# A change to a kernel

A Trainium2 kernel in raw Bass. Each change is traced through the code before it is run; then its result is given, and at the end why.

## The inputs

The reference program's inputs, by name, type and shape:

~~~text
x: float32 [3125, 64]
src: int32 [100000]
dst: int32 [100000]
edge_attr_64: float32 [100000, 64]
L0_gnn_Wq: float32 [64, 256]
L0_gnn_Wk: float32 [64, 256]
L0_gnn_Wv: float32 [64, 256]
L0_gnn_Wo: float32 [256, 64]
L0_gnn_gamma: float32 [64]
L0_gnn_beta: float32 [64]
L1_gnn_W0: float32 [3, 64, 64]
L1_gnn_b0: float32 [64]
L1_gnn_W1: float32 [3, 64, 64]
L1_gnn_b1: float32 [64]
L2_gnn_W1: float32 [64, 128]
L2_gnn_b1: float32 [128]
L2_gnn_ln_g: float32 [128]
L2_gnn_ln_b: float32 [128]
L2_gnn_W2: float32 [128, 64]
L2_gnn_b2: float32 [64]
L2_gnn_eps: float32 [1]
L3_gnn_fc_w: float32 [64, 64]
L3_gnn_attn_w: float32 [1, 128]
~~~

## The kernel

This version passes the check below. Parts that the changes do not touch are left out, as marked.

~~~python
from contextlib import ExitStack
import numpy as np
import concourse.bass as bass
import concourse.mybir as mybir
F32 = mybir.dt.float32
BF16 = mybir.dt.bfloat16
I32 = mybir.dt.int32
I16 = mybir.dt.int16
ALU = mybir.AluOpType
ACT = mybir.ActivationFunctionType
AX = mybir.AxisListType
P = 128
# ... lines 13 to 16 left out
NB = -(-N // P)
NP = NB * P
# ... lines 19 to 23 left out
W = 40
# ... lines 25 to 30 left out
Q = 4
# ... lines 32 to 41 left out
C2 = 40
CE = E // C2
TC = CE // TP
HALF = TC // 2
# ... lines 46 to 80 left out
class Own:
    def __init__(self, eng, sem, base=0):
        self.eng, self.sem, self.base, self.n = eng, sem, base, 0
    def did(self, ins):
        ins.then_inc(self.sem, 1)
        self.n += 1
        return self.n
    def settle(self, step=None):
        self.eng.wait_ge(self.sem, self.base + (step or self.n))
# ... lines 90 to 110 left out
def front(nc, I, S, sb, sem):
# ... lines 112 to 179 left out
    q = {n: sem("f_" + n) for n in (
# ... lines 181 to 186 left out
    S.clears = 1 + NB
    upto = lambda b: LATE + b * (C2 - LATE) // NB
    with nc.Block() as block:
        @block.sync
        def _(sp):
            sp.dma_start(src.rearrange("p (c t) -> p c t", t=TC), I["src"].rearrange("(c p t) -> p c t", p=TP, t=TC)).then_inc(q["src"], 16)
            sp.wait_ge(q["pads"], 3)
            for raw, to, done in ((I["src"], srcT, q["srcT"]), (I["dst"], dstT, q["dstT"])):
                cut = (TB - 1) * P * TP
                sp.dma_start(to[:, 0:TB - 1, :], raw[0:cut].rearrange("(c r e) -> r c e", r=P, e=TP)).then_inc(done, 16)
                sp.dma_start(to[0:TL, TB - 1, :], raw[cut:E].rearrange("(r e) -> r e", e=TP)).then_inc(done, 16)
# ... lines 198 to 253 left out
        def _(v):
# ... lines 255 to 266 left out
            own.did(v.tensor_copy(S.identb[:, :], S.ident[:, :]))
# ... lines 268 to 424 left out
        def _(act):
            def clear(c0, c1):
                act.dma_start(S.sorted[c0 * SLOTS:c1 * SLOTS, :].rearrange("(c p r) w -> p c (r w)", p=P, r=SLOTS // P),
                              zrow.unsqueeze(1).to_broadcast([P, c1 - c0, ZL])).then_inc(S.cleared, 16)
            act.wait_ge(q["zero"], 1)
            for n, k in enumerate((2, 4, 3, 0)):
                act.wait_ge(q["turned"], n + 1)
                for c0, c1, bank in ((0, 4, 4), (4, TB, 5)):
                    g0, g1 = c0 * P // T, min(c1 * P // T, G)
                    to = edges[0:TP, g0:g1, k, :] if k != 4 else edges.bitcast(I32)[0:TP, g0:g1, k, :]
                    act.copy(to, S.bank[bank + 2 * (n % 2)][0:TP, 0:(g1 - g0) * T].rearrange("p (g t) -> p g t", t=T)).then_inc(q["brought"], 1)
# ... lines 436 to 449 left out
            def kept(b0, b1):
                act.wait_ge(q["rt"], b1)
                for half in range(2):
                    for k in range(2):
                        act.dma_start(S.rt[half * D:(half + 1) * D, k:H:2, PAD + b0 * P:PAD + b1 * P],
# ... lines 455 to 562 left out
def bring_half(nc, I, S, sp, c, hf):
    part = slice(hf * HALF, (hf + 1) * HALF)
    by_edge = "(p t) f -> p t f"
    sp.dma_start(S.load[0:TP, hf, :, 0:D], I["edge_attr_64"][bass.ds(c * CE, CE), :].rearrange(by_edge, t=TC)[:, part, :]
                 ).then_inc(S.landed[hf], 16)
    with nc.allow_non_contiguous_dma(reason="two node numbers behind each row of features"):
        sp.dma_start(S.load[0:TP, hf, :, D:D + 2], S.pairs[bass.ds(c * CE, CE), :].rearrange(by_edge, t=TC)[:, part, :]
                     ).then_inc(S.landed[hf], 16)
    sp.dma_start(S.to[:, hf, :], S.pos[:, bass.ds(c * TC + hf * HALF, HALF)]).then_inc(S.landed[hf], 16)
def attend(nc, I, S, sb, sem):
# ... lines 573 to 591 left out
    q = {n: sem("a_" + n) for n in (
        "rwin0", "rwin1", "zero", "spot_free",
        "lo", "squares", "lo_free", "hot", "hot_free", "turned", "moved", "scores", "scores_free", "soft", "expo", "ao", "ao_free", "carrier",
        "edges_free", "counted", "count_free", "u", "u_free", "zeros", "proj", "proj_free", "own")}
    landed, got = ([sem(f"a_{n}{s}") for s in range(Q)] for n in ("edges", "got"))
    STEPS = 8
    half = NB * NP // 2
    third1, third2 = 32000, 64000
    SEEN = OFF[-1] + SUB
# ... lines 601 to 607 left out
    with nc.Block() as block:
        @block.sync
        def _(sp):
            n = quads_of(sp)
            def begin(i, s):
                g = sp.value_load(S.items[bass.ds(i, 1), 0:1], min_val=0, max_val=G - 1)
                sp.wait_ge(q["spot_free"], i + 1)
                sp.dma_start(spot[:, s, :], S.items[bass.ds(i, 1), :].to_broadcast([P, 2])).then_inc(landed[s], 16)
                sp.wait_ge(q["lo"], i + 1)
                sp.wait_ge(q["edges_free"], i + 1)
                sp.dma_start(edges[0:TP, s, :, :], S.edges[:, bass.ds(g, 1)].rearrange("p g k t -> p (g k) t")).then_inc(landed[s], 16)
            with sp.Fori(0, n) as j:
# ... lines 620 to 624 left out
            sp.dma_start(S.sorted[bass.ds(r + OVB, P), :], S.zrow[0:ROW].unsqueeze(0).to_broadcast([P, ROW])).then_inc(S.tail, 16)
            sp.wait_ge(S.padded, 1)
            for hf in range(2):
                bring_half(nc, I, S, sp, 0, hf)
        @block.gpsimd
        def _(g):
            g.memset(S.load[:, :, :, :], 0.0).then_inc(S.padded, 1)
# ... lines 632 to 636 left out
            g.memset(S.Apad[:, third2:2 * half].bitcast(F32), 0.0).then_inc(q["zero"], 1)
            with g.Fori(0, quads_of(g)) as j:
                for s in range(Q):
                    i = j * Q + s
                    g.wait_ge(landed[s], j * 32 + 32)
                    g.wait_ge(q["ao_free"], i + 1)
                    g.sem_inc(q["carrier"], 1)
                    for t in range(T):
                        g.indirect_dma_start(out=hsrc[:, s, t, :], out_offset=None, in_=S.h0[:, :],
                                             in_offset=bass.IndirectOffsetOnAxis(ap=edges.bitcast(I32)[:, s, 4, t:t + 1], axis=0)
                                             ).then_inc(got[s], 16)
        @block.vector
        def _(v):
# ... lines 650 to 659 left out
            v.memset(S.Apad[:, 2 * half:2 * half + PAD], 0.0).then_inc(q["zero"], 1)
            v.wait_ge(q["zero"], 5)
            def place(own, s, seen):
                v.wait_ge(landed[s], seen)
# ... lines 664 to 666 left out
            with v.Fori(0, quads_of(v)) as j:
                for s in range(Q):
# ... lines 669 to 674 left out
                    def add_counts(k):
                        w = W // 2 if k == 0 else SEEN - W // 2
                        part = S.Apad[:, 0:NB * NP].rearrange("p (b n) -> p b n", b=NB)[:, :, bass.ds(b + k * (W // 2), w)]
# ... lines 678 to 714 left out
                    if odd:
                        v.wait_ge(q["proj"], pair + 2)
                        own.step(v.tensor_tensor(S.hpw[:, bass.ds(before, SEEN)], S.hpw[:, bass.ds(before, SEEN)],
                                                 S.ps[0:D, 3584:3584 + SEEN], ALU.add))
                        v.tensor_tensor(S.hpw[:, bass.ds(b0, SEEN)], S.hpw[:, bass.ds(b0, SEEN)],
# ... lines 720 to 724 left out
            v.tensor_tensor(S.hpw[:, bass.ds(b, SEEN)], S.hpw[:, bass.ds(b, SEEN)], S.ps[0:D, 3584:3584 + SEEN], ALU.add)
        @block.scalar
        def _(act):
# ... lines 728 to 738 left out
            def window(s, seen):
                act.wait_ge(landed[s], seen)
                act.sem_inc(q["carrier"], 1)
                b = act.value_load(spot[0:1, s, 1:2], min_val=0, max_val=LASTB)
                act.dma_start(rwin[:, s % 2, :, :], S.rt[:, :, bass.ds(b, W)]).then_inc(q[f"rwin{s % 2}"], 16)
            def rows(n, s, seen):
                act.wait_ge(landed[s], seen)
# ... lines 746 to 753 left out
            with act.Fori(0, quads_of(act)) as j:
# ... lines 755 to 769 left out
        def _(pe):
# ... lines 771 to 787 left out
            def project(pair, c):
                pe.wait_ge(q["u_free"], pair * 2 + c + 1)
                pe.wait_ge(q["proj_free"], pair + 1)
                pe.sem_inc(q["carrier"], 1)
                to = S.ps[0:D, 3584:3584 + c * W].rearrange("d (s w) -> d s w", s=c)[:, :, 0:SEEN]
                for h in range(H):
                    mm = pe.matmul(to, S.Mo[:, h * D:(h + 1) * D], U[:, 0:c, h * W:h * W + SEEN],
# ... lines 795 to 804 left out
            with pe.Fori(0, n) as j:
# ... lines 806 to 834 left out
                    pe.sem_inc(q["lo_free"], 1)
                    pe.sem_inc(q["counted"], 1)
                    if odd:
                        project(pair, 2)
            weigh(n * Q, Q - 1)
            project(n * (Q // 2), 1)
def split3(nc, own, src, parts):
    v = nc.vector
    own.step(v.tensor_copy(parts[:, :, 0, :], src))
    own.step(v.tensor_tensor(src, src, parts[:, :, 0, :], ALU.subtract))
    own.step(v.tensor_copy(parts[:, :, 1, :], src))
    own.step(v.tensor_tensor(parts[:, :, 2, :], src, parts[:, :, 1, :], ALU.subtract))
TAKE = 2
AHEAD = 2
def take_back(S, sp, r, rows):
    counts = S.A.rearrange("p (b k n) -> p b k n", b=NB, k=2)
    sp.dma_start(counts[:, r:r + rows], S.counts[r:r + rows].rearrange("b k p n -> p b k n")).then_inc(S.back[r // TAKE], 16)
def spread(nc, I, S, sb, sem):
    f3 = [P, NB, D]
    flat = "p b f -> p (b f)"
    work = sb("w_work", [P, 6784], F32)
    view = lambda a, b: work[:, a:b]
    T0, T1, X = (view(k * NB * D, (k + 1) * NB * D).rearrange("p (b f) -> p b f", f=D) for k in range(3))
    T2 = X
    XT = view(5600, 5600 + 2 * P)[0:D, :].rearrange("p (s c) -> p s c", s=2)
    turnedY = view(5856, 5856 + 5 * D).rearrange("p (m f) -> p m f", m=5)
    fresh = view(6176, 6176 + 5 * D).rearrange("p (m f) -> p m f", m=5)
    offdiag = view(6176, 6176 + P // 2).bitcast(BF16)
    pieces = (S.R[:, 0:NB * SP3 * D // 2].bitcast(BF16), view(3200, 3200 + NB * SP3 * D // 2).bitcast(BF16))
    parts = S.R[:, 0:NB * SP3 * D // 2].bitcast(BF16).rearrange("p (b s f) -> p b s f", b=NB, s=SP3)
    dinv = sb("t_dinv", [P, 3, NB], F32)
    eps = sb("t_eps", [P, 1], F32)
    diag = view(5600, 5600 + P)
    L = S.L
    st = sb("t_st", [P, 4, NB], F32)[:, :, :]
    deg = sb("t_deg", [P, 4, NB], F32)
    gam = sb("t_gam", [P, 2, D], F32)
    ones = sb("t_ones", [P, 1], BF16)
    red = sb("c_red", [P, 2, D], F32)
    Wc = sb("c_w", [D, 2, 3, D], F32)
    bias = sb("c_b", [P, 2, D], F32)
    zeros = sb("c_zeros", [P, SP3 * D], BF16)
    UN = 5
    assert NB % UN == 0
    load, to = S.load, S.to
    GROUPS = ((0, 7), (7, 13), (13, 19), (19, NB))
    GN = len(GROUPS)
    GB = max(z - a for a, z in GROUPS)
    WIDE = GB * P
    size = lambda n: GROUPS[n % GN][1] - GROUPS[n % GN][0]
    cols_of = lambda n: slice(*GROUPS[n % GN])
    es = view(0, 2 * NB * ROW).rearrange("p (s b c) -> p s b c", s=2, b=NB)
    msg = view(4000, 4000 + 2 * GB * D).rearrange("p (s b f) -> p s b f", s=2, b=GB)
    lo = view(4896, 4896 + WIDE).bitcast(BF16).rearrange("p (s b w) -> p s b w", s=2, b=GB)
    ohg = view(5792, 5792 + SP3 * D // 2).bitcast(BF16)
    oslo = view(5888, 5888 + NB).bitcast(BF16)[:, 0:NB]
    ramp1 = view(5920, 5920 + P)
    ramp1b = view(6048, 6048 + P // 2).bitcast(BF16)
    hi128 = view(6112, 6112 + NB)
    ge0, ok = (view(6140 + 2 * NB * k, 6140 + 2 * NB * (k + 1)).rearrange("p (s b) -> p s b", s=2) for k in range(2))
    slo = view(6240, 6240 + NB).bitcast(BF16).rearrange("p (s b) -> p s b", s=2)
    oes = view(6700, 6700 + ROW)
    omsg = view(6444, 6444 + D)
    spot = view(6510, 6514).bitcast(I32).rearrange("p (s c) -> p s c", s=2)
    oidx = view(6514, 6518).bitcast(I32)
    ohT = S.R[:, 0:WIDE].bitcast(BF16).rearrange("p (s w) -> p s w", s=2)
    hw = S.R[:, 896:896 + SP3 * D].bitcast(BF16).rearrange("p (s k f) -> p s k f", s=2, k=SP3)
    dl = S.R[:, 1088:1088 + NB].bitcast(BF16).rearrange("p (s b) -> p s b", s=2)
    rampI = view(6522, 6522 + P).bitcast(I32)
    hiI = view(6650, 6650 + NB).bitcast(I32)
    left = S.R[:, 1116:1116 + 2 * GB * D].rearrange("p (s b f) -> p s b f", s=2, b=GB)
    low = S.R[:, 1116 + 2 * GB * D:1116 + 3 * GB * D].bitcast(BF16).rearrange("p (s b f) -> p s b f", s=2, b=GB)
    upper = lambda t: t.bitcast(BF16).rearrange("p s b (f u) -> p s b f u", u=2)[:, :, :, :, 1]
    mp = (upper(msg), upper(left), low)
    omp = view(6340, 6340 + SP3 * D // 2).bitcast(BF16).rearrange("p (d f) -> p d f", d=SP3)
    pidx = S.R[:, 1114:1116]
    pidxI = view(6675, 6676).bitcast(I32)
    q = {n: sem("t_" + n) for n in (
        "x", "h", "gam", "own", "pair", "back_v", "back_a", "hpt", "hpt_free", "one", "var", "root", "turned",
        "rdeg", "rootd", "store", "stored", "var2", "root2", "pads", "all", "row", "rowc")}
# ... lines 915 to 921 stand in the diff
    spans = [S.bank[k][:, 0:WIDE // 2].bitcast(BF16) for k in range(2)]
    assert 5 * 2 * NB + 25 <= 6444 and 1116 + GB * SP3 * D <= 2460 and 4896 + WIDE <= 5792
    groups = [(i, j, min(4, i - j)) for i in range(1, NB) for j in range(0, i, 4)]
    KEPT = (0, 2, 5, 10, 15, 20, NB)
    kept = [sem(f"t_kept{k}") for k in range(len(KEPT) - 1)]
# ... lines 927 to 932 stand in the diff
    ACC = 2048
    acc = S.ps[:, ACC:ACC + NB * D].rearrange("p (b f) -> p b f", f=D)
    def block_at(r, c):
        return S.A[:, r * NP + c * P:r * NP + (c + 1) * P]
    def pairs_of(eng):
        return eng.value_load(S.ovn[0:1, 6:7], min_val=1, max_val=-(-(C2 * MAXWIN2 + 1) // 2))
    def rest_of(eng):
        return eng.value_load(S.ovn[0:1, 1:2], min_val=1, max_val=-(-E // P))
    with nc.Block() as block:
        @block.sync
        def _(sp):
# ... lines 944 to 951 stand in the diff
                both(c)
            sp.wait_ge(q["pads"], 1)
            sp.dma_start(X[:, 0:NB - 1, :], I["x"][0:(NB - 1) * P, :].rearrange("(b p) f -> p b f", p=P)).then_inc(q["x"], 16)
            sp.dma_start(X[0:LAST, NB - 1, :], I["x"][(NB - 1) * P:N, :]).then_inc(q["x"], 16)
            sp.dma_start(gam[:, 0, :], I["L0_gnn_gamma"].unsqueeze(0).to_broadcast([P, D])).then_inc(q["gam"], 16)
            sp.dma_start(gam[:, 1, :], I["L0_gnn_beta"].unsqueeze(0).to_broadcast([P, D])).then_inc(q["gam"], 16)
            for k, (w, b) in enumerate(((I["L1_gnn_W0"], I["L1_gnn_b0"]), (I["L1_gnn_W1"], I["L1_gnn_b1"]))):
                sp.dma_start(Wc[:, k, :, :], w.rearrange("k i o -> i k o")).then_inc(qc["w"], 16)
                sp.dma_start(bias[:, k, :], b.unsqueeze(0).to_broadcast([P, D])).then_inc(qc["w"], 16)
            sp.dma_start(eps[:, :], I["L2_gnn_eps"].unsqueeze(0).to_broadcast([P, 1])).then_inc(q["gam"], 16)
            with sp.Fori(FEW, AFTER) as c:
                both(c)
            sp.wait_ge(q["turned"], 1)
            sp.dma_start(L.W1[0:D, :], I["L2_gnn_W1"]).then_inc(qc["tail"], 16)
            sp.dma_start(L.W1[D:D + 1, :], I["L2_gnn_b1"].unsqueeze(0)).then_inc(qc["tail"], 16)
            sp.dma_start(L.W2, I["L2_gnn_W2"]).then_inc(qc["tail"], 16)
            sp.dma_start(L.b2, I["L2_gnn_b2"].unsqueeze(0).to_broadcast([P, D])).then_inc(qc["tail"], 16)
            sp.dma_start(L.fc, I["L3_gnn_fc_w"]).then_inc(qc["tail"], 16)
            with nc.allow_non_contiguous_dma(reason="three columns of up to 128 values, once"):
                sp.dma_start(L.att, I["L3_gnn_attn_w"].rearrange("o (k c) -> c (o k)", k=2)).then_inc(qc["tail"], 16)
                sp.dma_start(L.g, I["L2_gnn_ln_g"].unsqueeze(1)).then_inc(qc["tail"], 16)
                sp.dma_start(L.b, I["L2_gnn_ln_b"].unsqueeze(1)).then_inc(qc["tail"], 16)
# ... lines 974 to 981 stand in the diff
                sp.wait_ge(qm["o_free"], k + 1)
                sp.dma_start(oes, S.sorted[bass.ds(k * P + OVB, P), :]).then_inc(qm["oes"], 16)
            sp.wait_ge(qm["ohg"], rest * 16)
            sp.wait_ge(props[3]["prod"], NB)
            for r in range(AHEAD):
                take_back(S, sp, r * TAKE, TAKE)
        @block.gpsimd
        def _(g):
            nc.clear_and_free_semaphores(S.done)
            g.iota(rampI, pattern=[[1, P]], base=1, channel_multiplier=0).then_inc(qm["consti"], 1)
# ... lines 992 to 1010 stand in the diff
                g.sem_inc(qr["carrier"], 1)
                g.tensor_scalar(oidx[:, 0:1], oes[:, D + 1:D + 2], -1.0, 0.0, ALU.add, ALU.max).then_inc(qm["oidx"], 1)
                g.wait_ge(qm["oidx"], k + 1)
                g.sem_inc(qr["carrier"], 1)
                g.indirect_dma_start(out=ohg, out_offset=None, in_=S.h3.rearrange("n s f -> n (s f)"),
                                     in_offset=bass.IndirectOffsetOnAxis(ap=oidx[:, 0:1], axis=0)).then_inc(qm["ohg"], 16)
        @block.tensor
        def _(pe):
            def turn_sums(g):
                if g >= 2:
                    pe.wait_ge(q["hpt_free"], g - 1)
                for b in range(8 * g, min(8 * g + 8, NB)):
                    mm = pe.transpose(S.ps[:, 3072 + 512 * (g % 2) + D * (b % 8):3072 + 512 * (g % 2) + D * (b % 8) + D],
                                      S.hpT[:, b * P:(b + 1) * P], S.ident[0:D, 0:D])
                mm.then_inc(q["hpt"], 1)
            turn_sums(0)
            turn_sums(1)
            pe.wait_ge(kept[0], 16)
            for n, (i, j, c) in enumerate(groups):
                if n == 52:
                    turn_sums(2)
                    turn_sums(3)
                if j == 0 and i in KEPT:
                    pe.wait_ge(kept[KEPT.index(i)], 16)
                if n >= 3:
# ... lines 1036 to 1042 stand in the diff
            pe.wait_ge(q["back_v"], len(groups))
            pe.wait_ge(q["back_a"], len(groups))
            for n in range(7):
                for b in range(4 * n, min(4 * n + 4, NB)):
                    if b % 4 == 0 and n >= 6:
                        pe.wait_ge(q["one"], n - 5)
                    mm = pe.matmul(S.bank[n % 6][:, (b % 4) * P:(b % 4 + 1) * P], S.A[:, b * (NP + P):b * (NP + P) + P],
                                   S.identb[:, :], start=True, stop=True)
                mm.then_inc(q["all"], 1)
            pe.wait_ge(q["one"], 7)
            for n in range(7):
                w = min(512, NP - 512 * n)
                if n == 6:
                    pe.wait_ge(q["rowc"], 1)
# ... lines 1057 to 1062 stand in the diff
                mm = pe.transpose(S.bank[7][:, b:b + 1], S.hpT[0:1, b * P:(b + 1) * P], S.ident[0:1, 0:1])
            mm.then_inc(q["turned"], 1)
            pe.wait_ge(qc["ready"], 1)
            pe.wait_ge(cl["wd"], 1)
            for b in range(NB + 1):
                if b < NB:
                    if b >= 2:
                        pe.wait_ge(cl["xt"], b - 1)
                    pe.transpose(S.bank[4 + b % 2][0:D, 0:P], T0[:, b, :], S.ident[:, :]).then_inc(cl["tp"], 1)
                if b >= 1:
                    c = b - 1
                    pe.wait_ge(cl["xt"], c + 1)
                    if c >= 2:
# ... lines 1076 to 1081 stand in the diff
                pe.sem_inc(qr["carrier"], 1)
                pe.transpose(S.bank[5][0:D, 0:P], fresh[:, m, :], S.ident[:, :]).then_inc(cl["tp"], 1)
            def weigh_block(b, m):
                pe.wait_ge(cl["xt"], b + NB + 1)
                pe.wait_ge(cl["yfree"], b + NB)
                pe.matmul(S.bank[6 + m % 2][:, 0:3 * D], XT[:, m % 2, :], Wc[:, 1, :, :].rearrange("p k o -> p (k o)"),
                          start=True, stop=True).then_inc(cl["y"], 1)
            def block_of(k, i, m, linear):
                p = props[k]
                part = pieces[k % 2]
                pe.wait_ge(p["free"], i * UN + m + 1)
                for j in range(NB):
                    if m == 0 and (j == 0 or j > 20):
                        pe.wait_ge(cl["lo"], NB * k + (21 if j == 0 else j + 1))
                    if linear and j == 8:
                        turn_block(i * UN + (m - 1), (m - 1) % UN)
                    if linear and j == 17:
# ... lines 1099 to 1104 stand in the diff
                    for m in range(UN):
                        block_of(k, 0, m, m >= 1)
                    for i in range(1, NB // UN):
                        for m in range(UN):
                            block_of(k, i, m, True)
                    turn_block(NB - 1, UN - 1)
                    weigh_block(NB - 1, UN - 1)
                else:
                    for i in range(NB // UN):
# ... lines 1114 to 1119 stand in the diff
                mm = pe.matmul(S.bank[4 + n][:, 0:w], diag, T0.rearrange(flat)[:, 512 * n:512 * n + w], start=True, stop=False,
                               skip_group_check=True)
            mm.then_inc(qm["seeded"], 1)
            pe.wait_ge(qm["dl"], 1)
            for n in range(2):
                for b in range(size(n)):
                    c = GROUPS[n][0] + b
                    mm = pe.transpose(spans[n][:, b * P:(b + 1) * P], dl[:, 0, c:c + 1].to_broadcast([P, P]), S.identb[:, :])
                mm.then_inc(qm["bc"], 1)
            pe.wait_ge(qm["hw0"], 16)
            pe.wait_ge(qm["oht"], 1)
            for b in range(size(0)):
                for d in range(SP3):
                    mm = pe.matmul(S.bank[2][:, b * D:(b + 1) * D], ohT[:, 0, b * P:(b + 1) * P], hw[:, 0, d, :],
                                   start=(d == 0), stop=(d == SP3 - 1))
            mm.then_inc(qm["hg"], 1)
            with pe.Fori(0, pairs_of(pe)) as jj:
                for s in range(2):
                    i = jj * 2 + s
                    def broadcast(n):
                        k, s1 = n % 2, (s + n // GN) % 2
                        if n == GN:
                            pe.wait_ge(qm["dl"], i + 2)
                        for b in range(size(n)):
# ... lines 1144 to 1149 stand in the diff
                        if n == GN:
                            pe.wait_ge(qm[f"hw{s1}"], jj * 16 + 16 + 16 * s)
                        pe.wait_ge(qm["oht"], i * GN + n + 1)
                        for b in range(size(n)):
                            for d in range(SP3):
                                mm = pe.matmul(S.bank[2 + k][:, b * D:(b + 1) * D],
                                               ohT[:, k, b * P:(b + 1) * P], hw[:, s1, d, :], start=(d == 0), stop=(d == SP3 - 1))
                        mm.then_inc(qm["hg"], 1)
                    def scatter(n):
                        k = n % 2
                        pe.wait_ge(qm["lo"], i * GN + n + 1)
                        pe.wait_ge(qm["low"], i * GN + n + 1)
                        for b in range(size(n)):
                            for d in range(SP3):
                                mm = pe.matmul(acc[:, GROUPS[n][0] + b, :], lo[:, k, b, :], mp[d][:, k, b, :], start=False, stop=False,
                                               skip_group_check=True)
                        mm.then_inc(qm["sc"], 1)
                    for n in range(GN):
                        gather(n + 1)
                        broadcast(n + 2)
                        scatter(n)
            with pe.Fori(0, rest_of(pe)) as k:
                pe.wait_ge(qm["omsg"], k + 1)
                for n in range(GN):
                    pe.wait_ge(qm["ob"], k * GN + n + 1)
                    for b in range(size(n)):
                        for d in range(SP3):
                            mm = pe.matmul(acc[:, GROUPS[n][0] + b, :], lo[:, n % 2, b, :], omp[:, d, :], start=False, stop=False,
                                           skip_group_check=True)
                    mm.then_inc(qm["ob_free"], 1)
        @block.scalar
        def _(act):
            def keep(k):
                r0, r1 = KEPT[k], KEPT[k + 1]
                act.dma_start(S.counts[r0:r1].rearrange("b k p n -> p b k n"), counts[:, r0:r1]).then_inc(kept[k], 16)
            for k in range(3):
                keep(k)
            for n, (i, j, c) in enumerate(groups):
                if j == 0 and i in STAGE:
                    keep(STAGE.index(i) + 3)
                act.wait_ge(q["pair"], n + 1)
                act.copy(S.A[:, i * NP + j * P:i * NP + (j + c) * P], S.bank[n % 3 * 2 + 1][:, 0:c * P]).then_inc(q["back_a"], 1)
            act.wait_ge(q["var"], 1)
            root(nc, st, NB).then_inc(q["root"], 1)
            act.wait_ge(q["store"], 1)
            act.dma_start(S.xs.rearrange("(p b) f -> p b f", p=P), X).then_inc(q["stored"], 16)
            act.wait_ge(q["var2"], 1)
            root(nc, st, NB).then_inc(q["root2"], 1)
            for n in range(7):
                w = min(512, NP - 512 * n)
                act.wait_ge(q["row"], n + 1)
                act.copy(S.hpT[0:1, 512 * n:512 * n + w], S.bank[n % 6][0:1, 0:w]).then_inc(q["rowc"], 1)
            act.wait_ge(q["rdeg"], 1)
            nc.scalar.activation(deg[:, 2, :], deg[:, 1, :], ACT.Sqrt).then_inc(q["rootd"], 1)
            def piece(k, b, d):
                return pieces[k % 2][:, bass.ds(b * (SP3 * D) + d * D, D)]
            def turned_block(b, n, slot, bank):
                act.wait_ge(cl["tp"], n + 1)
                nc.scalar.activation(XT[:, slot, :], bank[0:D, 0:P], ACT.Relu).then_inc(cl["xt"], 1)
            def scaled(b, n, m, bank):
                act.wait_ge(cl["y"], n + 1)
                nc.scalar.activation(turnedY[:, m, :], bank[:, 2 * D:3 * D], ACT.Copy, scale=dinv[:, 0, bass.ds(b, 1)]).then_inc(cl["t"], 1)
                act.wait_ge(cl["t"], n + 1)
            def high(k, b, src):
                act.copy(piece(k, b, 0), src).then_inc(cl["hi"], 1)
            def middle(k, b, src):
                act.wait_ge(cl["r"], b + NB * k + 1)
                act.copy(piece(k, b, 1), src).then_inc(cl["mid"], 1)
            act.wait_ge(cl["wd"], 2)
            for b in range(NB):
                if b >= 2:
                    act.wait_ge(cl["y"], b - 1)
                turned_block(b, b, b % 2, S.bank[4 + b % 2])
                if b >= UN:
                    act.wait_ge(cl["lo"], b - UN + 1)
                scaled(b, b, b % UN, S.bank[6 + b % 2])
                high(0, b, turnedY[:, b % UN, :])
                if b >= 1:
                    middle(0, b - 1, turnedY[:, (b - 1) % UN, :])
            middle(0, NB - 1, turnedY[:, (NB - 1) % UN, :])
            act.wait_ge(q["stored"], 16)
            for k in range(1, 4):
                with act.Fori(0, NB // UN) as i:
                    for m in range(UN):
                        b = i * UN + m
                        if k == 2:
                            act.wait_ge(cl["y"], b + NB)
                            turned_block(b, b + NB, m % 2, S.bank[5])
                            act.wait_ge(cl["lo"], b + (2 * NB - UN + 1))
                            scaled(b, b + NB, m, S.bank[6 + m % 2])
                            src = turnedY[:, m, :]
                        else:
                            act.wait_ge(props[k - 1]["sum"], b + 1)
                            src = T1.rearrange(flat)[:, bass.ds(b * D, D)]
# ... lines 1244 to 1257 left out
            def chunk_of(i):
                return act.value_load(S.items2[bass.ds(i, 1), 0:1], min_val=0, max_val=C2 - 1)
            def base_of(i):
                return act.value_load(S.items2[bass.ds(i, 1), 1:2], min_val=0, max_val=NP3 - P)
            def bring(i, s, g, b):
                act.dma_start(spot[:, s, :], S.items2[bass.ds(i, 1), :].to_broadcast([P, 2])).then_inc(qm[f"spot{s}"], 16)
                act.dma_start(hw[:, s, :, :], S.h3[bass.ds(b, P)]).then_inc(qm[f"hw{s}"], 16)
                act.wait_ge(qr["ready"], g * 2 + 2)
                act.dma_start(es[:, s, :, :], S.sorted[bass.ds(g * SLOTS, SLOTS), :].rearrange("(p b) c -> p b c", p=P)).then_inc(qm[f"es{s}"], 16)
# ... lines 1267 to 1271 left out
            with act.Fori(0, n) as jj:
                for s in range(2):
                    i = jj * 2 + s
                    for g in range(GN):
                        k, m = g % 2, size(g)
                        act.wait_ge(qm["x"], i * GN + g + 1)
# ... lines 1278 to 1287 left out
            act.sem_inc(qr["carrier"], 1)
        @block.vector
        def _(v):
# ... lines 1291 to 1293 left out
            own.step(v.tensor_scalar(offdiag, S.identb[:, :], -1.0, 1.0, ALU.mult, ALU.add))
# ... lines 1295 to 1329 left out
            v.sem_inc(qc["ready"], 1)
# ... lines 1331 to 1345 left out
            def block(t, b):
                return t[:, bass.ds(b * D, D)]
            def weighed(c, b, n, bank):
                v.wait_ge(cl["t"], n + 1)
                v.tensor_scalar(block(f1, b), bank[:, D:2 * D], dinv[:, 0, bass.ds(b, 1)], None, ALU.mult).then_inc(cl["y1"], 1)
                v.tensor_tensor(block(f0, b), bank[:, 0:D], bias[:, c, :], ALU.add).then_inc(cl["yfree"], 1)
                v.wait_ge(cl["y1"], n + 1)
            def remainder(k, b, src):
                v.wait_ge(cl["hi"], b + NB * k + 1)
                v.tensor_tensor(src, src, pieces[k % 2][:, bass.ds(b * (SP3 * D), D)], ALU.subtract).then_inc(cl["r"], 1)
            def lowest(k, b, src):
                v.wait_ge(cl["mid"], b + NB * k + 1)
                v.tensor_tensor(pieces[k % 2][:, bass.ds(b * (SP3 * D) + 2 * D, D)], src,
                                pieces[k % 2][:, bass.ds(b * (SP3 * D) + D, D)], ALU.subtract).then_inc(cl["lo"], 1)
            def summed(k, i, m, factor, target):
                p = props[k]
                mine = Own(v, p["own"], i * (UN * 2) + m * 2)
                b = i * UN + m
# ... lines 1364 to 1366 left out
                mine.step(v.scalar_tensor_tensor(block(target, b) if k != 1 else fresh[:, m, :], red[:, m % 2, :], dinv[:, factor, bass.ds(b, 1)], block(target, b),
                                                 ALU.mult, ALU.add))
                v.sem_inc(p["sum"] if k != 1 else cl["out"], 1)
            for b in range(NB):
                weighed(0, b, b, S.bank[6 + b % 2])
                remainder(0, b, turnedY[:, b % UN, :])
                if b >= 1:
                    lowest(0, b - 1, turnedY[:, (b - 1) % UN, :])
                if b == NB // 2:
                    v.sem_inc(props[0]["free"], UN)
            lowest(0, NB - 1, turnedY[:, (NB - 1) % UN, :])
            v.wait_ge(q["stored"], 16)
            def linear(i, m):
                b, slot = i * UN + (m - 1), (m - 1) % UN
# ... lines 1381 to 1383 left out
            for k in range(4):
                if k == 1:
                    for m in range(UN):
# ... lines 1387 to 1389 left out
                    with v.Fori(1, NB // UN) as i:
                        for m in range(UN):
                            summed(1, i, m, 2, f0)
                            linear(i, m)
                    v.sem_inc(props[2]["free"], UN)
                    linear(NB // UN, 0)
                else:
                    with v.Fori(0, NB // UN) as i:
                        for m in range(UN):
                            summed(k, i, m, 1 if k != 3 else 2, f1 if k != 3 else f0)
                            if k != 3:
                                remainder(k + 1, i * UN + m, block(f1, i * UN + m))
                                lowest(k + 1, i * UN + m, block(f1, i * UN + m))
                    if k != 3:
                        v.sem_inc(props[k + 1]["free"], UN)
# ... lines 1405 to 1440 left out
            with v.Fori(0, pairs_of(v)) as jj:
                for s in range(2):
                    i = jj * 2 + s
                    for n in range(GN):
                        k, m, cols = n % 2, size(n), cols_of(n)
                        v.wait_ge(qm["hg"], i * GN + n + 1)
                        v.wait_ge(qm["sc"], i * GN + n + 1)
                        v.tensor_tensor(msg[:, k, 0:m, :], S.bank[2 + k][:, 0:m * D].rearrange("p (b f) -> p b f", f=D),
                                        es[:, s, cols, 0:D], ALU.add).then_inc(qm["x"], 1)
                        there(1 - k, n + 1, i * GN)
                        v.wait_ge(qm["hi"], i * GN + n + 1)
# ... lines 1452 to 1454 left out
                        v.wait_ge(qm["rem"], i * GN + n + 1)
# ... lines 1456 to 1463 left out
            v.wait_ge(qm["sc"], pairs_of(v) * (2 * GN) + 2)
            v.sem_inc(qm["ob_free"], 2)
            REST = 8
            with v.Fori(0, rest_of(v)) as k:
# ... lines 1468 to 1470 left out
                def rows(n):
                    v.wait_ge(qm["ob_free"], k * GN + n + 1)
# ... lines 1473 to 1486 left out
                for n in range(2, GN):
                    rows(n)
                v.wait_ge(qm["ob_free"], k * GN + GN + 2)
                v.sem_inc(qm["o_free"], 1)
                assert mine.n == REST
def mlp(nc, I, S, sem):
# ... lines 1493 to 1495 left out
    W = GB * P
# ... lines 1497 to 1507 left out
    q = {n: sem("l_" + n) for n in (
# ... lines 1509 to 1702 left out
def gat(nc, I, S, sb, sem, out):
# ... lines 1704 to 1707 left out
    sc = sb("g_s", [P, 2, NB], F32)
# ... lines 1709 to 1714 left out
    q = {n: sem("g_" + n) for n in (
# ... lines 1716 to 1721 left out
    with nc.Block() as block:
        @block.scalar
        def _(act):
# ... lines 1725 to 1727 left out
            for b in range(NB):
                for k in range(NC):
                    act.wait_ge(q["y"], b * NC + k + 1)
                    part = wide[:, CUT[k]:CUT[k + 1]]
                    nc.scalar.activation(part, part, ACT.Exp, bias=sc[:, 1, b:b + 1]).then_inc(q["e"], 1)
# ... lines 1733 to 1770 left out
        def _(v):
            own = Own(v, q["own"])
            own.did(v.tensor_scalar(sc[:, 0, :], Z[:, :, D], 0.99, None, ALU.mult))
            own.did(v.tensor_scalar(sc[:, 1, :], Z[:, :, D], 0.01, None, ALU.mult))
# ... lines 1775 to 1798 left out
            for n in range(NB * NC):
# ... lines 1800 to 1802 left out
                v.scalar_tensor_tensor(wide[:, CUT[k]:CUT[k + 1]], r1[:, CUT[k]:CUT[k + 1]], sc[:, 0, b:b + 1],
# ... lines 1804 to 1810 left out
            den = sc.rearrange("p k b -> p (k b)")
# ... lines 1812 to 1832 left out
def build(nc, I, out):
    with ExitStack() as ctx:
# ... lines 1835 to 1837 left out
        def sem(name):
            taken.append(nc.alloc_semaphore(name))
            return taken[-1]
# ... lines 1841 to 1843 left out
        S = Shared()
        S.Apad = keep("A", [P, PAD + NB * NP], BF16)
        S.A = S.Apad[:, PAD:PAD + NB * NP]
        S.ident = keep("ident", [P, P], F32)
        S.identb = keep("identb", [P, P], BF16)
        S.count = keep("count", [1, 3], I32)
        S.ovn = keep("ovn", [1, 8], I32)
        S.cleared, S.tail, S.padded = (nc.alloc_semaphore(n) for n in ("cleared", "tail", "padded"))
        S.back = [nc.alloc_semaphore(f"back{k}") for k in range(-(-NB // TAKE))]
        S.landed = [nc.alloc_semaphore(f"landed{hf}") for hf in range(2)]
        S.ps = ctx.enter_context(nc.psum_tensor("ps", [P, 4096], F32))
        S.bank = [S.ps[:, 512 * k:512 * (k + 1)] for k in range(8)]
        S.items = dram("items", [P * IC, 2], I32)
        S.h0, S.xs, S.hs, S.x2 = (dram(n, [NP, D]) for n in ("h0", "x1", "h1", "x2"))
        S.edges = dram("edge_table", [TP, G, 5, T])
        S.rt = dram("rt", [2 * D, H, NPW])
        S.h3 = dram("h3", [NP3, SP3, D], BF16)
        S.items2 = dram("items2", [P * IC2, 2], I32)
        S.pairs = dram("edge_pairs", [E, 2])
        S.pos = dram("places", [P, C2 * TC], I32)
        S.sorted = dram("sorted_edges", [SORTED + SPARE, ROW])
        S.zrow = dram("zero_row", [ROW])
        S.counts = dram("counts", [NB, 2, P, NP // 2], BF16)
        with ExitStack() as graph:
            S.R = sb_in(graph)("R", [P, NPW], F32)
            loads = ctx.enter_context(ExitStack())
            S.load = sb_in(loads)("r_load", [P, 2, HALF, ROW], F32)
            S.to = sb_in(loads)("r_to", [P, 2, HALF], I32)
# ... lines 1872 to 1874 left out
            with ExitStack() as layer0:
# ... lines 1876 to 1878 left out
                with ExitStack() as scratch:
                    front(nc, I, S, sb_in(scratch), sem)
                S.before = list(taken)
                taken.clear()
                with ExitStack() as scratch:
                    attend(nc, I, S, sb_in(scratch), sem)
                S.done = list(taken)
                taken.clear()
            with ExitStack() as scratch:
                spread(nc, I, S, sb_in(scratch), sem)
            S.over = list(taken)
            loads.close()
            with ExitStack() as tail:
# ... lines 1892 to 1894 left out
                mlp(nc, I, S, sem)
                with ExitStack() as scratch:
                    gat(nc, I, S, sb_in(scratch), sem, out)
# ... lines 1898 to 1915 left out
~~~

## The check

Each version is built for the chip and then run in the instruction-level simulator with its race detector on. The run must end, and the outputs must be finite and agree with the reference within bounds. A version can fail by a data race, a semaphore race, a deadlock, NaN or inf, wrong values, a read of memory that it has not written, or a refusal by the build. The simulator fills memory that was never written with NaN and refuses most reads of bytes that still belong to an earlier tile.

## Change 1, to the kernel above

~~~diff
--- before.py
+++ after.py
@@ -915,7 +915,7 @@
     qc = {n: sem("c_" + n) for n in ("w", "ready", "var", "root", "x", "xdone", "hdone", "h", "tail", "stored", "zeros")}
     props = [{n: sem(f"c_{n}{k}") for n in ("prod", "free", "own", "sum") if (n, k) != ("sum", 1)} for k in range(4)]
     cl = {n: sem("k_" + n) for n in ("tp", "xt", "y", "t", "y1", "yfree", "hi", "r", "mid", "lo", "out", "wd")}
-    qr = {n: sem("r_" + n) for n in ("sc00", "sc01", "sc10", "sc11", "ready", "carrier")}
+    qr = {n: sem("r_" + n) for n in ("sc0", "sc1", "ready", "carrier", "pace")}
     qm = {n: sem("m_" + n) for n in (
         "es0", "es1", "hw0", "hw1", "spot0", "spot1", "const", "consti", "own", "own2", "dl", "bc", "oht", "hg", "x", "hi", "rem", "low", "lo",
         "sc", "seeded", "oes", "oidx", "ohg", "ob", "ob_free", "omsg", "o_free")}
@@ -927,6 +927,8 @@
     STAGE = (1, 4, 7)
     counts = S.A.rearrange("p (b k n) -> p b k n", b=NB, k=2)
     AFTER = 16
+    LEAD = 2
+    PACED = (0, 1, 3, 4, 6)
     FEW = 2
     RUN = HALF // 2
     RUNS = HALF // RUN
@@ -944,8 +946,7 @@
             sp.dma_start(T0, S.h0.rearrange("(b p) f -> p b f", p=P)).then_inc(q["h"], 16)
             def both(c):
                 for hf in range(2):
-                    for r in range(RUNS):
-                        sp.wait_ge(qr[f"sc{hf}{r}"], c * (16 * RUN) + 16 * RUN)
+                    sp.wait_ge(qr[f"sc{hf}"], c * (16 * HALF) + 16 * HALF)
                     sp.sem_inc(qr["ready"], 1)
                     bring_half(nc, I, S, sp, c + 1, hf)
             for c in range(FEW):
@@ -974,8 +975,7 @@
             with sp.Fori(AFTER, C2 - 1) as c:
                 both(c)
             for hf in range(2):
-                for r in range(RUNS):
-                    sp.wait_ge(qr[f"sc{hf}{r}"], C2 * 16 * RUN)
+                sp.wait_ge(qr[f"sc{hf}"], C2 * 16 * HALF)
                 sp.sem_inc(qr["ready"], 1)
             rest = rest_of(sp)
             with sp.Fori(0, rest) as k:
@@ -992,19 +992,21 @@
             g.iota(hiI, pattern=[[P, NB]], base=0, channel_multiplier=0).then_inc(qm["consti"], 1)
             g.iota(pidxI, pattern=[[0, 1]], base=0, channel_multiplier=1).then_inc(qm["consti"], 1)
             g.wait_ge(S.tail, 16)
-            with g.Fori(0, C2) as c:
+            def half(c, hf, pace):
+                g.wait_ge(S.landed[hf], c * 48 + 48)
+                g.sem_inc(qr["carrier"], 1)
+                for t in range(HALF):
+                    g.indirect_dma_start(out=S.sorted, out_offset=bass.IndirectOffsetOnAxis(ap=to[:, hf, t:t + 1], axis=0),
+                                         in_=load[:, hf, t, :], in_offset=None).then_inc(qr[f"sc{hf}"], 16)
+                    if pace and t % RUN == RUN - 1:
+                        g.wait_ge(qr["pace"], (c - LEAD) * 2 * RUNS + hf * RUNS + t // RUN + 1)
+                        g.sem_inc(qr["carrier"], 1)
+            for c in range(LEAD):
                 for hf in range(2):
-                    g.wait_ge(S.landed[hf], c * 48 + 48)
-                    g.sem_inc(qr["carrier"], 1)
-                    for t in range(HALF):
-                        g.indirect_dma_start(out=S.sorted, out_offset=bass.IndirectOffsetOnAxis(ap=to[:, hf, t:t + 1], axis=0),
-                                             in_=load[:, hf, t, :], in_offset=None).then_inc(qr[f"sc{hf}{t // RUN}"], 16)
-                        if t == HALF - 1:
-                            g.wait_ge(qr[f"sc{hf}0"], c * (16 * RUN) + 16 * RUN)
-                            g.sem_inc(qr["carrier"], 1)
-                        elif t == RUN - 1 and hf == 1:
-                            g.wait_ge(qr["sc01"], c * (16 * RUN) + 16 * RUN)
-                            g.sem_inc(qr["carrier"], 1)
+                    half(c, hf, False)
+            with g.Fori(LEAD, C2) as c:
+                for hf in range(2):
+                    half(c, hf, True)
             g.wait_ge(qc["stored"], 48)
             with g.Fori(0, rest_of(g)) as k:
                 g.wait_ge(qm["oes"], k * 16 + 16)
@@ -1036,7 +1038,9 @@
                     pe.wait_ge(q["back_v"], n - 2)
                     pe.wait_ge(q["back_a"], n - 2)
                 for m in range(c):
-                    pe.matmul(S.bank[n % 3 * 2][:, m * P:(m + 1) * P], block_at(i, j + m), S.identb[:, :], start=True, stop=True)
+                    mm = pe.matmul(S.bank[n % 3 * 2][:, m * P:(m + 1) * P], block_at(i, j + m), S.identb[:, :], start=True, stop=True)
+                if n % 7 == 6:
+                    mm.then_inc(qr["pace"], 1)
                 for m in range(c):
                     mm = pe.matmul(S.bank[n % 3 * 2 + 1][:, m * P:(m + 1) * P], block_at(j + m, i), S.identb[:, :], start=True, stop=True)
                 mm.then_inc(q["pair"], 1)
@@ -1057,6 +1061,8 @@
                 for j in range(NB):
                     mm = pe.matmul(S.bank[n % 6][0:1, 0:w], ones[:, :], S.A[:, j * NP + 512 * n:j * NP + 512 * n + w],
                                    start=(j == 0), stop=(j == NB - 1))
+                    if j == NB // 2:
+                        mm.then_inc(qr["pace"], 1)
                 mm.then_inc(q["row"], 1)
             pe.wait_ge(q["rowc"], 7)
             for b in range(NB):
@@ -1076,6 +1082,8 @@
                         pe.wait_ge(cl["yfree"], c - 1)
                     pe.matmul(S.bank[6 + c % 2][:, 0:3 * D], XT[:, c % 2, :], Wc[:, 0, :, :].rearrange("p k o -> p (k o)"),
                               start=True, stop=True).then_inc(cl["y"], 1)
+                    if c % 3 == 2:
+                        pe.sem_inc(qr["pace"], 1)
             def turn_block(b, m):
                 pe.wait_ge(cl["out"], b + 1)
                 pe.wait_ge(cl["xt"], b + NB)
@@ -1099,6 +1107,8 @@
                         weigh_block(i * UN + (m - 1), (m - 1) % UN)
                     mm = pe.matmul(S.bank[m][:, 0:SP3 * D], block_at(j, i * UN + m),
                                    part[:, j * SP3 * D:(j + 1) * SP3 * D], start=(j == 0), stop=(j == NB - 1))
+                    if j == NB // 2 and (i * UN + m) % 2 == 1:
+                        mm.then_inc(qr["pace"], 1)
                 mm.then_inc(p["prod"], 1)
             for k in range(4):
                 if k == 1:
@@ -1114,6 +1124,7 @@
                         for m in range(UN):
                             block_of(k, i, m, False)
             pe.sem_inc(qm["sc"], 2)
+            pe.sem_inc(qr["pace"], 4)
             pe.wait_ge(qc["h"], 2)
             for n in range(4):
                 w = min(512, NB * D - 512 * n)
@@ -1144,6 +1155,8 @@
                             c = GROUPS[n % GN][0] + b
                             mm = pe.transpose(spans[k][:, b * P:(b + 1) * P], dl[:, s1, c:c + 1].to_broadcast([P, P]),
                                               S.identb[:, :])
+                            if b == 0 and s * GN + n - 2 in PACED:
+                                mm.then_inc(qr["pace"], 1)
                         mm.then_inc(qm["bc"], 1)
                     def gather(n):
                         k, s1 = n % 2, (s + n // GN) % 2
~~~

### Trace

1. The diff, hunk by hunk.
 - `qr`: `sc00..sc11` become `sc0`, `sc1`, and `pace` is added, so six semaphores become five.
 - Constants `LEAD = 2` and `PACED` (five entries) are added.
 - `both(c)` and the final waits on sync use one wait per half, at `16 * HALF` per chunk.
 - gpsimd: the scatter loop becomes `half(c, hf, pace)`. Chunks 0 and 1 are unrolled and unpaced, and chunks 2..39 are in a Fori with waits on `pace`. The waits on the scatters' own semaphores go.
 - tensor: `pace` increments are added in the pair groups, the row sums, the first linear layer, `block_of`, as `sem_inc(..., 4)`, and in `broadcast`.
 No buffer, bank or shape changes.

2. Sizes. `GROUPS` and `KEPT` run past 19 and 20, `NB % 5 == 0`, and seven 512-wide pieces cover NP, so NB = 25 and NP = 3200. The old names stopped at `sc{hf}1`, with index `t // RUN`, so HALF = 2·RUN and RUNS = 2. The test `t % RUN == RUN - 1` therefore fires twice per half, four times per chunk.

3. Completion waits. Are the merged semaphores exact? Each half adds HALF scatters of 16 to `sc{hf}`. At c = 0 sync waits for 16·HALF, the whole sum. The next scatters from that half need `landed[hf]` at (c+1)·48 + 48, and those loads follow the sync wait. No later increment can therefore fill the count. At the end `C2 * 16 * HALF` is again the entire sum. One full-count wait covers what the two former waits covered.

4. Removed gpsimd waits. Did they protect memory? They made Pool wait for earlier scatters of its own, leaving about two runs in flight. `load` and `to` of a half are overwritten only by `bring_half(..., c + 1, hf)`, after sync's full wait. Readers of `S.sorted` go through `qr["ready"]`, which sync raises after the same wait. The `oes` reads follow the last sync waits in sync's program order. Reuse thus remains closed by sync.

5. More scatters can now be outstanding: up to both halves, four runs instead of two. Could two scatters meet on one row of `S.sorted`? Two runs from different halves already overlapped in the old text: hf 1's first run was issued while `sc01` was open. The positions themselves are computed in lines left out. The Trainium skill's hang page warns of too many descriptors for the Pool carveout; the exact number held per scatter is not given there. The bound of two halves comes from `landed`, so the growth is finite. This remains a small risk.

6. Pace demand. Last wait: c = 39, hf = 1, second run: 37·4 + 2 + 1 + 1 = 152. First wait: c = 2, value 1. To have issued all of chunk c, Pool must have passed (c-2)·4 + 3; the last wait of the chunk comes after its last scatter.

7. Pace supply before the pair loop.
 - Groups: the sum of ceil(i/4) for i = 1..24 is 84; n % 7 == 6 occurs 12 times.
 - Row sums: j == 12 once in each of 7 passes, so 7.
 - Linear layer: c = 2, 5, ..., 23, so 8.
 - `block_of`: the i loops are Python ranges; the odd blocks of 25 number 12, and four k give 48.
 - `sem_inc`: 4.
 The total is 79. Each trip of the pair loop adds five: s = 0 gives indices 0, 1, 3, and s = 1 gives 4, 6. Index `s*GN + n - 2` runs 0..7, because `broadcast(n + 2)` is called with n + 2 = 2..5.

8. Can the supply need chunks that the pacing withholds? Before the pair loop the tensor engine needs `x`, `gam` and weights from sync. Sync issues these after `both(0)` and `both(1)`, which need only chunks 0 and 1, and `LEAD` leaves those unpaced. Sync then runs c = 2..15, needing pace 55 for chunk 15, then waits for `turned`, which does not depend on chunk 15. The tail loads come after that. Their readers are not printed in this stretch; 75 increments precede the `sem_inc` of 4.

9. Inside the pair loop, `bring` needs `ready` at `g * 2 + 2`. With 79 units, chunks through 21 issue: 19·4 + 3 = 79. Assume the least load, one item per chunk in chunk order. If chunks 0..c are ready, items through about c-2 finish even with two items of lookahead. That gives 79 + 2.5·(c-1), less one for rounding, against 4c - 1 needed for chunk c+1. This holds while c is at most about 51, beyond 39. Middle check, c = 21: about 128 against 83. Last, c = 38: about 170 against 151. The total of 20 pairs gives 179, above 152. More items per chunk only add. The item order is made in lines left out; chunk order is the natural reading of `chunk_of`, but is not shown.

10. Which instructions carry two increments? In the groups, the pace `mm` is the last of the first bank's matmuls, and `pair` goes on the last of the second bank's. In the row sums and in `block_of`, j = 12 differs from j = 24. In `broadcast`, b = 0 differs from the last b, since every size is at least 6. None is doubled, and every `mm` is assigned before use. `half` is local to `spread`, and all its names exist before the call.

11. Semaphore race on `pace`? Only the tensor engine raises it, but two kinds mix. The `sem_inc` at c = 2 follows the row sums' increments; `pe.wait_ge(q["rowc"], 7)` already proves those complete. The increments in `block_of` come after the `sem_inc`s. The `sem_inc(..., 4)` follows block 23 of k = 3 with block 24's matmuls between and no wait. The PSUM page says a sequencer-only increment can fire while a matmul is in flight, so the 4 may land before block 23's 1. Both are positive, and Pool's wait on `pace` guards no bytes: it only delays scatters whose sources were proved by `landed`. The possible harm is a strict detector calling it ambiguous; whether it treats one engine's increments as ordered is not shown.

12. The register wait `(c - LEAD) * 2 * RUNS + ...` starts at c = 2, so it is never negative. The value after the last pace wait only grows, and nothing resets it inside the block.

13. Weighing: data ordering is kept by sync's full counts, and the pacing supply exceeds demand at first, middle and last chunks. The riskiest point is the unwaited `sem_inc(qr["pace"], 4)`, then a pacing deadlock. The riskiest access is the reload of `load` under longer-running scatters, closed by `sp.wait_ge(qr[f"sc{hf}"], c * (16 * HALF) + 16 * HALF)`. The forecast is a pass, with a semaphore race as the chief alternative.

Verdict before the run: it passes the check (chance of passing: 70 in 100).

### Result

The version failed with a semaphore race.

~~~text
SemaphoreRace: PE (I-8028) increments semaphore 218:r_pace from 75 to 79 and is not ordered after Pool (I-3919)'s wait for it >= 74, which can be met by PE (I-7936) (incremented it to 74) and also by this update: on hardware the wait may pass after either.
~~~

## Trying a fix

Step 11 found it. The message's 75 to 79 is `pe.sem_inc(qr["pace"], 4)`; its 74 is the matmul of block 21 in the last `block_of` pass. The repair here is to order the 4 after those matmuls. PE waiting for `props[3]["prod"]` at `NB` does this, leaving the count at 79.

~~~diff
--- before.py
+++ after.py
@@ -1125,4 +1125,5 @@
                             block_of(k, i, m, False)
             pe.sem_inc(qm["sc"], 2)
+            pe.wait_ge(props[3]["prod"], NB)
             pe.sem_inc(qr["pace"], 4)
             pe.wait_ge(qc["h"], 2)
~~~

The 25th `prod` increment sits on block 24's last matmul, after every `pace` matmul of the pass, so the 4 now follows increments 74 and 75. PE has issued all 25 blocks before it waits, so the wait adds no deadlock. The linear layer's increments of 1 already follow the `rowc` wait, and later `pace` matmuls follow the 4. What remains is a fault hidden behind the first: pacing in the pair loop or more scatters in flight. A pass is likelier. Chance of passing: 77 in 100.

The patched version passed the check.

The run confirms that TensorE's wait for `props[3]["prod"]` at `NB` orders the 4 behind the pass's matmuls, and that the pacing reaches the end; the patched version was not run on a chip. It cures the fault and keeps the change whole. It gives up handing out the 4 while block 24's matmuls are in flight. Moving the 4 below `pe.wait_ge(qc["h"], 2)` would likely also serve, though that semaphore's increments are left out.

## Why change 1 failed

The Trainium skill's PSUM page states the rule: a sequencer-only instruction waits only for earlier instructions to be dispatched, while an engine-attached increment fires on completion. Before the change Pool waited on its scatters' own semaphores, each raised by one kind of increment.

On a chip the early pass is possible but guards no bytes. `landed` proves the scatters' sources and sync's full counts protect reuse, so only Pool's pace would shift.

The trace in hindsight. Step 11 reached the pair but dismissed it: "Both are positive, and Pool's wait on `pace` guards no bytes". Harmless data was taken as enough, although the check lists "a semaphore race" as a failure in itself. Calling the detector's treatment of one engine's increments unknown was no reason to forecast a pass: the rule cited in the same step already leaves a `sem_inc` unordered after an earlier matmul's increment where no wait or explicit drain proves that matmul complete.

Step 11 also says block 24 stands between with "no wait". `pe.wait_ge(p["free"], i * UN + m + 1)` is printed there. With the 5 credits given beforehand it likely proves blocks through 19 only, though the lines that raise `free` after those credits are left out; the message shows that block 21's increment is open besides block 23's. Taking Pool's waits one by one near 75 would have shown that those for 74 and 75 can be met by either source.

Step 4's "about two runs in flight" and step 5's "four runs instead of two" are low for the old code. In hf 0 the old code could have `sc11`'s run and both new runs outstanding, which is three. The pacing totals 79 and 152 recount correctly.

To carry over. When one semaphore is raised both by completions of an engine's instructions and by a later `sem_inc` on the same queue, check that the `sem_inc` is ordered after those completions, or after every wait that they are meant to meet. A wait that guards no data still fails this check if either increment can meet it.
